# A change to a kernel

A Trainium2 kernel in raw Bass. Each change is traced through the code before it is run; then its result is given, and at the end why.

## The inputs

The reference program's inputs, by name, type and shape:

~~~text
x: float32 [6250, 256]
src: int32 [100000]
dst: int32 [100000]
L0_gnn_W: float32 [256, 256]
L0_gnn_a_l: float32 [1, 4, 64]
L0_gnn_a_r: float32 [1, 4, 64]
L0_ffn_W_gat: float32 [256, 16]
L0_ffn_att_src: float32 [4, 4]
L0_ffn_att_dst: float32 [4, 4]
L0_ffn_b_gat: float32 [16]
L0_ffn_ln_gamma: float32 [16]
L0_ffn_ln_beta: float32 [16]
L0_ffn_W1: float32 [4, 256, 512]
L0_ffn_b1: float32 [4, 512]
L0_ffn_W2: float32 [4, 512, 256]
L0_ffn_b2: float32 [4, 256]
L0_ffn_edge_index: int32 [2, 131072]
~~~

## The kernel

This version passes the check below. Parts that the changes do not touch are left out, as marked.

~~~python
import numpy as np
from contextlib import ExitStack
import concourse.bass as bass
from concourse import mybir
from concourse.alu_op_type import AluOpType as ALU
F32 = mybir.dt.float32
F16 = mybir.dt.float16
BF16 = mybir.dt.bfloat16
I32 = mybir.dt.int32
F32R = mybir.dt.float32r
ACT = mybir.ActivationFunctionType
AX_X = mybir.AxisListType.X
P = 128
LANE_BITS = 7
HEADS = 4
# ... lines 16 to 23 left out
LAST_CODE = 2.0 - 2.0 ** -10
NOWHERE = 1 << 20
# ... lines 26 to 31 stand in the diff
    def step(self, ins):
        ins.then_inc(self.sem, 1)
        self.n += 1
        return self.base + self.n
    def wait(self, value=None):
        self.eng.wait_ge(self.sem, self.base + self.n if value is None else value)
    def enter(self, r, per_round):
        self.before, self.per_round = self.base + self.n, per_round
# ... lines 40 to 53 left out
SLOT_BITS = 17
SLOTS = 1 << (SLOT_BITS - LANE_BITS)
# ... lines 56 to 64 left out
def runs_of(bits, *layouts):
    out = []
    for b in sorted(bits, key=layouts[0].get, reverse=True):
        steps = [lay[b] for lay in layouts]
# ... lines 69 to 73 left out
def pairs(buf, offset, dims):
# ... lines 75 to 81 left out
    turn, up, down, first, second = [], [], [], 0, da
# ... lines 83 to 85 left out
        first, second = da, 0
# ... lines 87 to 104 left out
        self.buf = [sb("code", [P, SLOTS]), sb("spare", [P, SLOTS])]
        self.half = sb("half", [P, SLOTS // 2])
# ... lines 107 to 110 left out
    def sync(self, sp):
        sp.dma_start(self.key[:, :], self.key_dram.rearrange("(p j) -> p j", p=self.rows)).then_inc(self.s_load, 16)
        sp.dma_start(self.val[:, :], self.val_dram.rearrange("(p j) -> p j", p=self.rows)).then_inc(self.s_load, 16)
# ... lines 114 to 131 left out
    def short_levels(self, v, levels, after=None):
# ... lines 133 to 189 left out
        for at in range(8):
# ... lines 191 to 204 left out
    def tensor(self, pe, first):
        with pe.Fori(first, LONG) as n:
            self.turn_over(pe, n)
            self.turn_back(pe, n)
# ... lines 209 to 214 left out
        self.col, self.newrun = sb("col", [P, J], I32), sb("newrun", [P, J], BF16)
# ... lines 216 to 229 left out
        self.n, self.many = sb("n", [P, T, 2]), sb("many", [P, T])
        self.first, self.last = sb("first", [P, T + 1]), sb("last", [P, T])
        self.count, self.none, self.before_t = sb("count", [P, T]), sb("none", [P, T]), sb("before_t", [P, T])
        self.spare_t = sb("spare_t", [P, T])
        self.shift, self.corner = sb("shift", [P, P]), sb("corner", [P, P])
# ... lines 235 to 271 left out
        for part, mask in enumerate((((1 << bits) - 1) << (COL_BITS + LANE_BITS), (P - 1) << COL_BITS)):
# ... lines 273 to 284 left out
        for half in range(2):
# ... lines 286 to 291 left out
        for half in range(2):
# ... lines 293 to 317 left out
        t, q, at = self.t, self.q, slice(lo, hi)
# ... lines 319 to 328 left out
        t, q, at = self.t, self.q, slice(lo, hi)
# ... lines 330 to 343 left out
        self.index, self.J, self.q, self.c, self.code = index, index.J, q, c, order.out
# ... lines 345 to 359 left out
        code = self.code[:, :].bitcast(I32)
# ... lines 361 to 444 left out
    def sync(self, sp):
        sp.wait_ge(self.s_zero, 32)
        sp.wait_ge(self.s_set, 16 * self.runs.T)
        sp.dma_start(self.seed[:, :, :], self.starts.rearrange("(p j) h -> p j h", p=P)).then_inc(self.s_seed, 16)
    def vector(self, v):
        q = self.q
        q.eng = v
        v.wait_ge(self.s_row0, 16)
        v.wait_ge(self.s_seed, 16)
        q.step(v.tensor_copy(self.seed[:, 0, :], self.row0[:, :]))
        q.wait()
        for h in range(HEADS):
            q.step(v.tensor_tensor_scan(self.seed[:, :, h], self.runs.newrun[:, :], self.seed[:, :, h], -BIG, ALU.add, ALU.max))
        q.wait()
class Attend:
    RING = 3
    def __init__(self, nc, top, q, ctx, tag, runs, own_edge, carry, table, D, unit, picked):
        def sb(name, s, dt=F32):
            return ctx.enter_context(nc.sbuf_tensor(f"{tag}_{name}", s, dt))
        def sem(name):
            return top.new(f"{tag}_{name}")
        J, U, W = runs.J, unit, D + 2 * HEADS
        assert J % U == 0
        self.runs, self.own_edge, self.table, self.D, self.U, self.W, self.J = runs, own_edge, table, D, U, W, J
        self.units, self.F, self.picked = J // U, D // HEADS, picked
# ... lines 470 to 472 left out
        self.ring = [sb(f"ring{i}", [P, U, W]) for i in range(self.RING)]
        self.score, self.high = sb("score", [P, HEADS, U]), [sb(f"high{i}", [P, HEADS, U + 1]) for i in range(2)]
        self.drop = sb("drop", [P, 2, HEADS, U])
        self.factor = ctx.enter_context(nc.psum_tensor(f"{tag}_factor", [P, 2, HEADS, U], F32))
# ... lines 477 to 496 stand in the diff
        sp.dma_start(self.sums[rows:rows + 1, :], self.nothing[:, :]).then_inc(self.s_nothing, 16)
        for u in range(self.units):
# ... lines 499 to 506 stand in the diff
    def begin_vector(self, v):
        U, q = self.U, self.q
        q.eng = v
        v.memset(self.nothing[:, 0:self.D + HEADS], 0.0).then_inc(self.s_blank, 1)
        v.memset(self.nothing[:, self.D + HEADS:self.W], -BIG).then_inc(self.s_blank, 1)
        q.step(v.memset(self.high[1][:, :, U:U + 1], -BIG))
        q.step(v.memset(self.carry[:, :], 0.0))
        q.step(v.memset(self.drop[:, :, :, :], 0.0))
        q.wait()
        v.sem_inc(self.s_drop, 1)
    def scores(self, v, u):
        U, D, F, W, runs, q = self.U, self.D, self.F, self.W, self.runs, self.q
        rows, z = self.ring[u % self.RING], u % self.RING
        high, prior = self.high[u % 2], self.high[1 - u % 2]
        new = runs.newrun[:, u * U:(u + 1) * U]
        v.wait_ge(self.s_rows[z], 16 * sum(U - self.picked[i] for i in range(z, u + 1, self.RING)))
        q.step(v.tensor_tensor(self.score[:, :, :], self.own_edge[:, :, u * U:(u + 1) * U],
# ... lines 524 to 526 left out
        q.step(v.scalar_tensor_tensor(out=self.score[:, :, :], in0=self.score[:, :, :], scalar=SLOPE,
                                      in1=self.score[:, :, :], op0=ALU.mult, op1=ALU.max))
# ... lines 529 to 539 left out
        v.sem_inc(self.s_drop, 1)
        q.step(v.tensor_copy(rows[:, :, D + HEADS:W], high[:, :, 1:U + 1].rearrange("p h u -> p u h")))
    def weigh(self, v, u):
        self.weigh_first(v, u)
        self.weigh_second(v, u)
    def weigh_first(self, v, u):
        U, D, F, q = self.U, self.D, self.F, self.q
        rows = self.ring[u % self.RING]
        q.eng = v
        v.wait_ge(self.s_exp, u + 2)
        weight, decay = self.factor[:, 0, :, :], self.factor[:, 1, :, :]
        n, step = HEADS, 1024 // D
        for a in range(0, U, step):
            b = min(a + step, U)
# ... lines 554 to 567 left out
    def weigh_second(self, v, u):
        q, rows = self.q, self.ring[u % self.RING]
        q.eng = v
        self.scan(v, u, self.D // 4, self.D)
        q.wait()
        v.tensor_copy(self.carry[:, :], rows[:, self.U - 1, :]).then_inc(self.s_scanned, 1)
        v.wait_ge(self.s_scanned, u + 1)
    def exponents(self, a, u):
# ... lines 576 to 583 stand in the diff
        def sem(name):
# ... lines 585 to 599 stand in the diff
        self.ps_rows = [ctx.enter_context(nc.psum_tensor(f"pick_rows{i}", [P, 512], F32)) for i in range(self.BANKS)]
        self.s_att, self.s_code, self.s_turned, self.s_codes = sem("att"), sem("code"), sem("turned"), sem("codes")
        self.s_node, self.s_hot = sem("node"), sem("hot")
        self.s_kept, self.s_done = sem("kept"), sem("done")
    def place(self, nc, ctx, temps):
        def sb(name, s, dt=F32):
            return ctx.enter_context(nc.sbuf_tensor(f"pick_{name}", s, dt))
        n, S, D = self.n, self.SPAN, self.D
# ... lines 608 to 610 left out
        self.code, self.whole, self.node, self.group = [temps[:, i * n:(i + 1) * n] for i in range(4)]
    def load(self, sp):
        sp.dma_start(self.att[:, :], self.att_dram.partition_broadcast(P)).then_inc(self.s_att, 16)
    def codes_vector(self, v):
        q, n, U, D, S, G = self.q, self.n, self.U, self.D, self.SPAN, self.G
        q.eng = v
        def do(ins):
            q.step(ins)
# ... lines 619 to 633 stand in the diff
        q.wait()
        do(v.tensor_scalar(self.group, self.tile[:, :], float(S), None, ALU.is_ge))
        for g in range(2, G):
            do(v.scalar_tensor_tensor(out=self.group, in0=self.tile[:, :], scalar=float(g * S), in1=self.group,
                                      op0=ALU.is_ge, op1=ALU.add))
        q.step(v.scalar_tensor_tensor(out=self.tile[:, :], in0=self.group, scalar=-float(S), in1=self.tile[:, :],
                                      op0=ALU.mult, op1=ALU.add))
        q.step(v.scalar_tensor_tensor(out=self.code, in0=self.group, scalar=float(P), in1=self.code,
                                      op0=ALU.mult, op1=ALU.add))
# ... lines 643 to 648 left out
    def table_vector(self, v, spare):
        q, T, D, S, G = self.q, self.T, self.D, self.SPAN, self.G
# ... lines 651 to 655 left out
        rest = spare[:, 0:size].rearrange("p (g d s) -> p g d s", g=G, s=S)
# ... lines 657 to 667 left out
        v.sem_inc(self.s_kept, self.BANKS)
# ... lines 669 to 671 left out
    def begin_tensor(self, pe, s_rows, batches):
        pe.wait_ge(self.s_code, 1)
        for i in range(self.n // self.ROUND):
            if i == 4:
                pe.wait_ge(s_rows, batches)
# ... lines 677 to 690 stand in the diff
            row = i * self.COLS + k
            last = pe.matmul(self.ps_node[:, k * P:(k + 1) * P], self.first[:, row:row + 1].to_broadcast([P, P]),
                             self.codes[:, bass.ds(at, P)], start=True, stop=True)
        return last
    def tensor(self, pe, r, slot):
        G, per = self.G, self.ROUND // self.COLS
        i, half = divmod(slot, 2)
        if half == 0:
            pe.wait_ge(self.s_hot, r * (per * G) + (i + 1) * G)
            self.nodes(pe, r * P + (i + 1) // per * P, (i + 1) % per)
        for k in range(2):
            pe.wait_ge(self.s_kept, r * self.ROUND + (slot * 2 + k + 1))
            last = self.column(pe, self.ps_rows[k], i % 2, half * 2 + k)
        return last
    def column(self, pe, bank, z, k):
        S, G, D = self.SPAN, self.G, self.D
        for g in range(G):
            for part in range(2):
# ... lines 709 to 736 stand in the diff
        q.eng = v
        chunk, half = divmod(slot, 2)
        u, first, many, i = self.chunk[chunk]
# ... lines 740 to 742 left out
        at = first + i * self.COLS + 2 * half
        if i == 0 and half == 0 and u >= att.RING:
            v.wait_ge(att.s_stored[u % att.RING], 16 * (u // att.RING))
        v.wait_ge(self.s_kept, self.BANKS + slot * 2 + 2)
# ... lines 747 to 756 left out
    def end_vector(self, v):
        v.sem_inc(self.s_done, 1)
class Collect:
    SPACE = (3 + 4 * HEADS) * P
    def __init__(self, nc, top, q, ctx, tag, runs, att, acc, c, space, psum=None, stored=(), patches=None, mended=None):
        def sb(name, s, dt=F32):
            return ctx.enter_context(nc.sbuf_tensor(f"{tag}_{name}", s, dt))
        def sem(name):
            return top.new(f"{tag}_{name}")
        def ps(name):
            return ctx.enter_context(nc.psum_tensor(f"{tag}_{name}", [P, 512], F32))
        self.runs, self.att, self.acc, self.c, self.stored = runs, att, acc, c, stored
# ... lines 769 to 774 left out
        self.spread = square(2 + 3 * HEADS, HEADS + 1)
# ... lines 776 to 779 left out
        self.q, self.s_spread, self.s_seen, self.s_gap = q, sem("spread"), sem("seen"), sem("gap")
        self.s_share, self.s_linked, self.s_turn, self.s_turned = sem("share"), sem("linked"), sem("turn"), sem("turned")
        self.s_sum, self.s_tail, self.s_two, self.s_scale = sem("sum"), sem("tail"), sem("two"), sem("scale")
# ... lines 783 to 786 left out
        runs, att = self.runs, self.att
# ... lines 788 to 802 left out
    def bring(self, g, t):
        g.indirect_dma_start(self.acc[:, t, :], None, self.att.sums,
                             bass.IndirectOffsetOnAxis(ap=self.runs.end_idx[:, t:t + 1], axis=0),
                             bounds_check=self.att.sums.shape[0] - 1, oob_is_err=False).then_inc(self.s_acc[t // BATCH], 16)
# ... lines 807 to 810 left out
        att, runs, c, D, q = self.att, self.runs, self.c, self.att.D, self.q
# ... lines 812 to 823 left out
        att, runs, c, D, F, W = self.att, self.runs, self.c, self.att.D, self.att.F, self.att.W
# ... lines 825 to 880 left out
        att, c, D, F = self.att, self.c, self.att.D, self.att.F
# ... lines 882 to 900 left out
        T, D = runs.T, att.D
# ... lines 902 to 905 left out
        self.s_hot, self.s_base, self.s_even = top.new(f"{tag}_hot"), top.new(f"{tag}_base"), top.new(f"{tag}_even")
        self.banks = [self.ps_high, self.ps_row, self.ps_turn, self.ps_sum]
        self.pairs = [(i, min(i + 2, BATCH)) for i in range(0, BATCH, 2)]
# ... lines 909 to 920 left out
        at = slice(g * BATCH, (g + 1) * BATCH)
# ... lines 922 to 929 left out
        D, F = self.att.D, self.att.F
# ... lines 931 to 940 left out
        (lo, hi), D = self.pairs[b], self.att.D
# ... lines 942 to 944 left out
        (lo, hi), D = self.pairs[b], self.att.D
# ... lines 946 to 955 left out
        T, D, DIM = n_tiles, w_dram.shape[1], x_dram.shape[1]
        K = DIM // P
        self.T, self.D, self.DIM, self.K, self.N, self.batches = T, D, DIM, K, x_dram.shape[0], T // BATCH
# ... lines 959 to 964 left out
        self.std, self.rstd, self.shift = sb("std", [P, T]), sb("rstd", [P, T]), sb("shift", [P, T])
# ... lines 966 to 972 left out
        N, full, D = self.N, self.N // P, self.D
# ... lines 974 to 987 left out
        q, D, K = self.q, self.D, self.K
# ... lines 989 to 1000 left out
    def statistics(self, v, g, meanwhile=None):
        q, at = self.q, slice(g * BATCH, (g + 1) * BATCH)
        mean, gap, var, std = self.mean[:, at], self.gap[:, at], self.var[:, at], self.std[:, at]
        rstd, shift, stats = self.rstd[:, at], self.shift[:, at], self.stats[:, at, :]
# ... lines 1005 to 1015 left out
        q.step(v.scalar_tensor_tensor(out=var, in0=gap, scalar=0.25, in1=var, op0=ALU.mult, op1=ALU.add))
# ... lines 1017 to 1023 left out
        q.step(v.scalar_tensor_tensor(out=shift, in0=mean, scalar=-0.5, in1=rstd, op0=ALU.mult, op1=ALU.mult))
# ... lines 1025 to 1052 left out
        self.psT, self.psH = [ps(f"psT{i}") for i in range(2)], [ps(f"psH{i}") for i in range(2)]
        self.s_tab, self.s_own, self.s_kept = [sem("tab0"), sem("tab1")], sem("own_tab"), sem("own_kept")
        self.total, self.negative, self.square = self.mean, self.gap, self.var
        self.junk, self.eps = sb("junk", [P, 4, self.DIM]), sb("eps", [P, 1])
        self.s_sum, self.s_negative, self.s_eps = sem("sum"), sem("negative"), sem("eps")
        assert self.AHEAD + sum(a + b for a, b in self.BESIDE) == self.T + 2
    def store(self, sp):
        for g in range(self.batches):
            at = slice(g * BATCH, (g + 1) * BATCH)
            sp.wait_ge(self.s_rows, (g + 1) * BATCH)
            sp.dma_start(self.table.rearrange("(t p) d -> p t d", p=P)[:, at, :], self.rows[:, g % 2, :, 0:self.D + HEADS])\
                .then_inc(self.s_tab[g % 2], 16)
        sp.wait_ge(self.s_kept, self.batches)
        sp.dma_start(self.own_table.rearrange("(t p) h -> p t h", p=P), self.own[:, :, :]).then_inc(self.s_own, 16)
        for z in range(2):
            sp.wait_ge(self.s_tab[z], 16 * len(range(z, self.batches, 2)))
        sp.wait_ge(self.s_own, 16)
    def gpsimd(self, g):
        for b in range(self.batches):
            g.wait_ge(self.s_rows, (b + 1) * BATCH)
            g.tensor_copy(self.own[:, b * BATCH:(b + 1) * BATCH, :], self.rows[:, b % 2, :, self.D + HEADS:])\
                .then_inc(self.s_kept, 1)
# ... lines 1075 to 1077 left out
        q, at = self.q, slice(g * BATCH, (g + 1) * BATCH)
# ... lines 1079 to 1086 left out
        at = slice(g * BATCH, (g + 1) * BATCH)
# ... lines 1088 to 1153 left out
        first = self.AHEAD + sum(a + b for a, b in self.BESIDE[:level])
# ... lines 1155 to 1162 left out
        self.col, self.acc, self.x_mid = col, col.acc, x_mid
        self.xnT, self.rows, self.table, self.own_table = xnT, rows, table, own_table
        self.recip = sb("recip", [P, self.T, HEADS])
        self.psT, self.psH = [ps(f"psT{i}") for i in range(2)], [ps(f"psH{i}") for i in range(2)]
        self.s_added, self.s_early, self.s_mid, self.s_tab = sem("added"), sem("stored_early"), sem("stored"), sem("table")
    def store(self, sp, ffn):
        TW = self.D + HEADS
# ... lines 1170 to 1214 left out
        K, TW = self.K, self.D + HEADS
# ... lines 1216 to 1236 left out
        K, W, col = self.K, self.D + 2 * HEADS, self.col
# ... lines 1238 to 1277 left out
class Experts:
    BT, LAG = 7, 5
    HALVES = ((0, 4), (4, 7))
    PAIRS = ((0, 2), (2, 4), (4, 6), (6, 7))
    def __init__(self, nc, ctx, xnT, w1_dram, b1_dram, w2_dram, b2_dram, n_tiles):
# ... lines 1283 to 1285 left out
        self.rounds = n_tiles // self.BT
# ... lines 1287 to 1294 left out
        self.psH = [ctx.enter_context(nc.psum_tensor(f"ffn_psH{i}", [P, 512], F32)) for i in range(2)]
        self.psY = [ctx.enter_context(nc.psum_tensor(f"ffn_psY{i}", [P, 512], F32)) for i in range(2)]
        self.STEPS = E * self.FT
        self.steps = self.rounds * self.STEPS
        assert self.FT == len(self.PAIRS)
        self.s_w, self.s_step, self.s_hidden, self.s_hid, self.s_prod = sem("w"), sem("step"), sem("hidden"), sem("hid_made"), sem("prod")
        self.s_kept, self.s_b2, self.s_w2 = [sem("kept0"), sem("kept1")], sem("b2"), sem("w2")
# ... lines 1302 to 1304 left out
        at = [sum(sizes[:i]) for i in range(len(sizes) + 1)]
# ... lines 1306 to 1309 left out
    def load_first(self, sp):
        E, K = self.E, self.K
# ... lines 1312 to 1316 left out
    def load_second(self, sp):
        E = self.E
# ... lines 1319 to 1322 left out
    def hidden(self, pe, r, s):
        FT, K, BT, HID, half = self.FT, self.K, self.BT, self.HID, self.BT * P // 2
        e, f = divmod(s, FT)
        for part in range(2):
            pe.wait_ge(self.s_hid, r * (2 * self.STEPS) + (2 * s + part + 1))
# ... lines 1328 to 1332 left out
    def product(self, pe, r, n):
        FT, DIM = self.FT, self.DIM
        e, j = divmod(n % self.STEPS, FT)
        lo, hi = self.PAIRS[j]
        pe.wait_ge(self.s_prod, r * self.STEPS + (n + 1))
        for t in range(lo, hi):
            for f in range(FT):
                last = pe.matmul(self.psY[j % 2][:, (t - lo) * DIM:(t - lo + 1) * DIM],
# ... lines 1341 to 1379 stand in the diff
        a.wait_ge(self.s_hidden, r * self.STEPS + (s + 1))
        for part in range(2):
            a.activation(self.hid[:, e % 2, f, part * half:(part + 1) * half], self.psH[part][:, 0:half],
                         ACT.Gelu, bias=self.b1[:, s:s + 1]).then_inc(self.s_hid, 1)
    def store(self, a, r, n):
        e, j = divmod(n % self.STEPS, self.FT)
        if j % 2:
            (lo, hi), s_kept = self.HALVES[j // 2], self.s_kept[j // 2]
            a.wait_ge(self.s_prod, r * self.STEPS + (n + 3))
            a.dma_start(self.products[bass.ds(r + n // self.STEPS, 1), :, e, lo:hi, :].rearrange("o p t d -> (o p) t d"),
                        self.prod[:, lo:hi, :]).then_inc(s_kept, 16)
    def all_kept(self, eng):
        for s_kept in self.s_kept:
            eng.wait_ge(s_kept, 16 * self.E * self.rounds + 16)
# ... lines 1394 to 1396 left out
    def add(self, v, n):
        e, j = n // self.FT, n % self.FT
        lo, hi = self.PAIRS[j]
        if j % 2 == 0:
            v.wait_ge(self.s_kept[j // 2], 16 * e + 16)
        v.tensor_tensor(self.prod[:, lo:hi, :], self.psY[j % 2][:, 0:(hi - lo) * self.DIM].rearrange("p (t d) -> p t d", d=self.DIM),
                        self.b2[:, e % self.E, :].unsqueeze(1).to_broadcast([P, hi - lo, self.DIM]), ALU.add)\
            .then_inc(self.s_prod, 1)
    def collect_psum(self):
        return [ps[:, :] for ps in self.psH + self.psY]
    def freed_by_scalar(self, pe):
        pe.wait_ge(self.s_hid, 2 * self.rounds * self.E * self.FT + 2)
class Mix:
    R = 3
    BY_PE, ORDER = (0, 1, 2, 4), (0, 1, 3, 2, 5, 4, 6)
    PAIRS = tuple((a, min(a + 2, BATCH)) for a in range(0, BATCH, 2))
    HALVES = ((0, 4), (4, BATCH))
    def __init__(self, nc, ctx, gates, ffn, x, space, x_dram, out_dram, ident, banks, diagonals):
        rounds, _, E, B, DIM = ffn.products.shape
# ... lines 1416 to 1418 left out
        self.ident, self.banks = ident, banks
        def sem(name):
            return ctx.enter_context(nc.semaphore(f"mix_{name}"))
# ... lines 1422 to 1434 left out
        self.s_ring = [[sem(f"ring{z}_{half}") for half in range(2)] for z in range(self.R)]
    def bring(self, eng, i, half):
        z, (lo, hi) = i % self.R, self.HALVES[half]
        for e in range(self.E):
# ... lines 1439 to 1454 stand in the diff
            for half, (lo, hi) in enumerate(self.HALVES):
                if before in self.BY_PE:
                    sp.wait_ge(self.s_tile, self.BY_PE.index(before) * BATCH + hi)
                else:
                    sp.wait_ge(self.s_v, self.done[before] - self.E * (BATCH - hi))
                self.bring(sp, i, half)
# ... lines 1461 to 1472 left out
    def tensor(self, pe):
        E, DIM = self.E, self.DIM
# ... lines 1475 to 1489 left out
    def add(self, v, i):
        n = self.BY_PE.index(i)
        v.wait_ge(self.s_in, 16)
        for j, (lo, hi) in enumerate(self.PAIRS):
            v.wait_ge(self.s_tile, n * BATCH + hi)
            x = self.x[:, i * BATCH + lo:i * BATCH + hi, :]
            v.tensor_tensor(x, self.bank(n, j)[:, 0:(hi - lo) * self.DIM].rearrange("p (t d) -> p t d", d=self.DIM), x, ALU.add)\
                .then_inc(self.s_v, 1)
    def store(self, a, i):
        B, full = BATCH, self.N // P
        a.wait_ge(self.s_v, self.done[i])
        lo, hi = i * B, min((i + 1) * B, full)
        a.dma_start(self.out_dram[lo * P:hi * P, :].rearrange("(t p) d -> p t d", p=P), self.x[:, lo:hi, :])\
            .then_inc(self.s_out, 16)
# ... lines 1504 to 1508 left out
    def weigh(self, v, i):
        B, E, z = BATCH, self.E, i % self.R
        first = self.done[i] - E * B
        v.wait_ge(self.s_in, 16)
        for half, (lo, hi) in enumerate(self.HALVES):
            self.brought(v, i, half)
            self.weigh_half(v, i, z, first + E * lo, lo, hi)
# ... lines 1516 to 1530 left out
    for op, step in ((ALU.is_lt, -1.0), (ALU.is_ge, 1.0)):
# ... lines 1532 to 1545 left out
        self.steps = -(-edges // (LIVE * CHAINS))
        self.M, self.T, self.chunks = self.steps * LIVE, n_tiles, self.steps * CHAINS
        self.slots = self.M * CHAINS
        self.rows = P * self.chunks
        M, T = self.M, n_tiles
        self.col, self.end_lane = sb("col", [P, self.chunks + CHAINS], I32), sb("end_lane", [P, self.chunks], F16)
# ... lines 1552 to 1745 left out
    def tensor(self, pe):
        ranks = self.ranks
        pe.wait_ge(self.s_colf, 1)
        self.turn_index(pe, 0, self.colf.rearrange("p (k l) -> p k l", k=self.index.steps))
        ranks.begin_rows(pe)
        batches = self.index.T // BATCH
        for t in range(self.index.T):
            ranks.rows(pe, 0, 0, t)
            b, k = divmod(t, BATCH)
            if t == 0:
                ranks.count_past(pe)
            elif b and k == 1:
                ranks.nexts(pe, b - 1, (b - 1) * BATCH, b * BATCH)
        ranks.nexts(pe, batches - 1, (batches - 1) * BATCH, self.index.T)
        pe.wait_ge(self.s_ends, 1)
        self.turn_index(pe, 1, self.end)
# ... lines 1762 to 1833 left out
        def store(r, first, z, b):
            sp.wait_ge(self.s_out, r * (GROUPS * per) + ((first * GROUPS + z) * per + 1 + (b + 1) * NP + 2))
            sp.dma_start(sums[:, bass.ds(r * CHAINS + (first * CHAINS + z * WIDE + b * SUB), SUB), :],
                         self.ring[z][:, b * SUB:(b + 1) * SUB, :]).then_inc(self.s_stored[z][b], 16)
# ... lines 1838 to 1901 left out
    def weigh(self, a, n, z):
        TW, W = self.TW, self.W
        a.wait_ge(self.s_drop, n(GROUPS, z + 1))
        a.activation(self.both[:, 0:HEADS, :], self.drop[:, :, :], ACT.Exp).then_inc(self.s_exp, 1)
        a.wait_ge(self.s_back, n(GROUPS, z + 1))
        a.activation(self.ring[z][:, :, TW:W], self.highest, ACT.Copy).then_inc(self.s_out, 1)
# ... lines 1908 to 2065 left out
    def begin(self, v):
        self.q = Steps(v, self.s_v)
        self.q.step(v.memset(self.earlier[:, :, :], 0.0))
        self.q.wait()
        for a in range(1, self.E):
            self.q.step(v.memset(self.earlier[:, a, 0:a], 1.0))
        self.q.wait()
# ... lines 2073 to 2150 left out
def gnn_moe_kernel(nc, x_dram, src, dst, W, a_l, a_r, W_gat, att_src, att_dst, b_gat, ln_gamma, ln_beta, W1, b1, W2,
# ... lines 2152 to 2162 left out
    with ExitStack() as ctx:
# ... lines 2164 to 2247 left out
        with ExitStack() as stage:
# ... lines 2249 to 2256 left out
            with nc.Block() as block:
# ... lines 2258 to 2339 left out
                def _(v):
# ... lines 2341 to 2386 left out
        with ExitStack() as second:
# ... lines 2388 to 2390 left out
            spread = Spread(nc, sems, q, second, "at2", runs, rows2[:, :, TW2:TW2 + HEADS], own_table2, TW2 + HEADS)
            with ExitStack() as stage:
# ... lines 2393 to 2400 left out
                pick = Pick(nc, stage, q, runs, rows2, att_src,
                            own[:, :, :].rearrange("p t h -> p (t h)"), c["each16"][:, :, :].rearrange("p a b -> p (a b)"),
                            c, D2, UNIT2)
                att = Attend(nc, sems, q, stage, "at2", runs, own_edge, carry, table2, D2, UNIT2, pick.counts)
# ... lines 2405 to 2411 left out
                with ExitStack() as brief:
                    ffn.place(nc, brief)
                    pick.place(nc, brief, ffn.hid_space)
                space = sb("late_space", [P, Mix.R * BATCH * W1.shape[0] * DIM], where=stage)
                mix = Mix(nc, stage, gates, ffn, xnT[:, :, :].rearrange("p k n -> p (k n)").rearrange("p (t d) -> p t d", d=DIM),
# ... lines 2417 to 2424 stand in the diff
                        mid.load(sp)
                        pick.load(sp)
                        spread.clear_starts(sp)
# ... lines 2428 to 2434 stand in the diff
                    def _(g):
                        join.bring_tails(g)
                        behind = 4
                        for b in range(mid.batches + behind):
# ... lines 2439 to 2441 left out
                            if b >= behind:
                                g.wait_ge(mid.s_rows, b - behind + 1)
                                for t in range((b - behind) * BATCH, (b - behind + 1) * BATCH):
# ... lines 2445 to 2451 stand in the diff
                                col.patch(g)
                            col.bring(g, t)
                        col.all_brought(g)
                    @block.vector
                    def _(v):
# ... lines 2457 to 2464 left out
                        pick.codes_vector(v)
                        att.begin_vector(v)
                        v.wait_ge(mid.s_rows, mid.batches)
# ... lines 2468 to 2517 stand in the diff
                        col.begin_vector(v)
                        col.vector(v)
                        gates.vector(v, 0)
                        v.sem_inc(mix.s_gates, 1)
                        gates.vector(v, 1)
                        v.sem_inc(mix.s_gates, 1)
                        for i in Mix.ORDER:
                            if i in Mix.BY_PE:
                                mix.add(v, i)
                            else:
# ... lines 2528 to 2538 stand in the diff
                        a.wait_ge(mid.s_early, 16 * mid.EARLY)
# ... lines 2540 to 2550 stand in the diff
                        mix.diagonals(a, 0, 0, 1)
                        gates.self_weights(a, 1)
                        mix.diagonals(a, 1, 0, 0)
# ... lines 2554 to 2564 left out
                        mix.end(a)
                    @block.tensor
                    def _(pe):
# ... lines 2568 to 2580 stand in the diff
    import concourse.bacc as _bacc
    from concourse.bass_utils import run_bass_kernel_spmd as _run
# ... lines 2583 to 2597 left out
~~~

## The check

Each version is built for the chip and then run in the instruction-level simulator with its race detector on. The run must end, and the outputs must be finite and agree with the reference within bounds. A version can fail by a data race, a semaphore race, a deadlock, NaN or inf, wrong values, a read of memory that it has not written, or a refusal by the build. The simulator fills memory that was never written with NaN and refuses most reads of bytes that still belong to an earlier tile.

## Change 1, to the kernel above

~~~diff
--- before.py
+++ after.py
@@ -26,6 +26,7 @@
 EVENLY = (0, 112), (112, 127)
 BATCH = 7
 HALF_BITS = 12
+FIRST_UNIT = 12
 class Steps:
     def __init__(self, eng, sem, base=0):
         self.eng, self.sem, self.base, self.n = eng, sem, base, 0
@@ -477,20 +478,17 @@
         self.s_rows = [sem(f"rows{i}") for i in range(self.RING)]
         self.s_stored = [sem(f"stored{i}") for i in range(self.RING)]
         self.q, self.s_drop, self.s_exp, self.s_scanned = q, sem("drop"), sem("exp"), sem("scanned")
-    def gpsimd(self, g, s_step, steps, paced):
-        U, TW, many = self.U, self.D + HEADS, (self.U - self.picked[1]) // steps
+    def gpsimd(self, g):
+        U, TW = self.U, self.D + HEADS
         for u in range(self.units):
             z = u % self.RING
             if u >= self.RING:
                 g.wait_ge(self.s_stored[z], 16 * (u // self.RING))
             for k in range(U - self.picked[u]):
-                at = u * steps + k // many - (2 if u == 0 else 0)
-                if k % many == 0 and u < paced and at > 0:
-                    g.wait_ge(s_step, at)
                 g.indirect_dma_start(self.ring[z][:, k, 0:TW], None, self.table,
                                      bass.IndirectOffsetOnAxis(ap=self.runs.col[:, u * U + k:u * U + k + 1], axis=0))\
                     .then_inc(self.s_rows[z], 16)
-    def sync(self, sp, meanwhile, early):
+    def sync(self, sp):
         U, rows = self.U, P * self.J
         sums = self.sums[0:rows, :].rearrange("(p j) w -> p j w", p=P)
         sp.wait_ge(self.s_blank, 2)
@@ -499,8 +497,6 @@
             z = u % self.RING
             sp.wait_ge(self.s_scanned, u + 1)
             sp.dma_start(sums[:, u * U:(u + 1) * U, :], self.ring[z][:, :, :]).then_inc(self.s_stored[z], 16)
-            if u + 1 == early:
-                meanwhile()
         for z in range(self.RING):
             sp.wait_ge(self.s_stored[z], 16 * len(range(z, self.units, self.RING)))
         sp.wait_ge(self.s_nothing, 16)
@@ -576,8 +572,9 @@
         a.wait_ge(self.s_drop, u + 2)
         a.activation(self.factor[:, :, :, :], self.drop[:, :, :, :], ACT.Exp).then_inc(self.s_exp, 1)
 class Pick:
-    COLS, SPAN, BANKS, ROUND = 4, 25, 2, 32
-    PER_UNIT, MORE, LAST = 16, 8, 24
+    COLS, SPAN, BANKS, ROUND = 4, 25, 2, 40
+    SLOTS = ROUND // 2
+    FEW, MANY, PAIRS = 16, 20, 6
     def __init__(self, nc, ctx, q, runs, rows, att_dram, kept, codes, c, D, unit):
         def sb(name, s, dt=F32):
             return ctx.enter_context(nc.sbuf_tensor(f"pick_{name}", s, dt))
@@ -585,15 +582,11 @@
             return ctx.enter_context(nc.semaphore(f"pick_{name}"))
         self.units, self.U, self.D, self.T = runs.J // unit, unit, D, runs.T
         self.q, self.runs, self.rows, self.att_dram, self.c = q, runs, rows, att_dram, c
-        last = self.units - 1
-        self.stretches = [(u, unit - self.PER_UNIT, self.PER_UNIT) for u in range(1, last)] + \
-            [(last - 1, unit - self.PER_UNIT - self.MORE, self.MORE), (last, unit - self.LAST, self.LAST)]
-        self.chunk = [(u, first, many, i) for u, first, many in self.stretches for i in range(many // self.COLS)]
-        self.counts = [sum(many for w, _, many in self.stretches if w == u) for u in range(self.units)]
+        self.counts = [self.MANY if u % 2 and u < 2 * self.PAIRS else self.FEW for u in range(self.units)]
+        self.chunk = [(u, unit - many, many, i) for u, many in enumerate(self.counts) for i in range(many // self.COLS)]
         self.n, self.chunks = sum(self.counts), len(self.chunk)
-        self.early = (last - 1) * self.PER_UNIT
         self.G, S = -(-self.T // self.SPAN), self.SPAN
-        assert self.n == self.chunks * self.COLS == 8 * self.ROUND and self.early % self.ROUND == 0
+        assert self.n == self.chunks * self.COLS and self.n % self.ROUND == 0 and self.n // self.ROUND < 8
         self.lane, self.att, self.first = kept[:, 0:self.G], kept[:, self.G:self.G + D], sb("first", [P, self.ROUND], F16)
         self.codes = codes
         self.ps_node = ctx.enter_context(nc.psum_tensor("pick_node", [P, 512], F32))
@@ -619,15 +612,14 @@
             q.wait()
         col = self.runs.col[:, :].rearrange("p (u k) -> p u k", k=U)
         whole, node = self.whole.bitcast(I32), self.node.bitcast(I32)
+        both, pairs = self.FEW + self.MANY, self.PAIRS
         for to, shift, mask in ((whole, LANE_BITS, (1 << (COL_BITS - LANE_BITS)) - 1), (node, 0, P - 1)):
-            q.step(v.tensor_scalar(to[:, 0:self.early].rearrange("p (u k) -> p u k", k=self.PER_UNIT),
-                                   col[:, 1:self.units - 1, U - self.PER_UNIT:U], shift, mask,
-                                   ALU.logical_shift_right, ALU.bitwise_and))
-            at = self.early
-            for u, first, many in self.stretches[self.units - 2:]:
-                q.step(v.tensor_scalar(to[:, at:at + many], col[:, u, first:first + many], shift, mask,
-                                       ALU.logical_shift_right, ALU.bitwise_and))
-                at += many
+            paired = to[:, 0:pairs * both].rearrange("p (u k) -> p u k", k=both)
+            rest = to[:, pairs * both:n].rearrange("p (u k) -> p u k", k=self.FEW)
+            for out, code in ((paired[:, :, 0:self.FEW], col[:, 0:2 * pairs:2, U - self.FEW:U]),
+                              (paired[:, :, self.FEW:both], col[:, 1:2 * pairs:2, U - self.MANY:U]),
+                              (rest, col[:, 2 * pairs:self.units, U - self.FEW:U])):
+                q.step(v.tensor_scalar(out, code, shift, mask, ALU.logical_shift_right, ALU.bitwise_and))
         q.wait()
         q.step(v.tensor_copy(self.tile[:, :], whole))
         q.step(v.tensor_copy(self.code, node))
@@ -677,14 +669,14 @@
             lo, hi = i * self.ROUND, (i + 1) * self.ROUND
             last = pe.transpose(self.ps_rows[i // 4][0:self.ROUND, i % 4 * P:(i % 4 + 1) * P], self.code[:, lo:hi],
                                 self.c["ident"][:, :])
-            if i % 4 == 3:
+            if i in (3, self.n // self.ROUND - 1):
                 last.then_inc(self.s_turned, 1)
         pe.wait_ge(self.s_codes, 2)
         self.nodes(pe, 0, 0).then_inc(self.s_node, 1)
     def begin_scalar(self, a):
-        for i in range(2):
+        for i, many in enumerate((4, self.n // self.ROUND - 4)):
             a.wait_ge(self.s_turned, i + 1)
-            a.activation(self.codes[0:self.ROUND, i * 512:(i + 1) * 512], self.ps_rows[i][0:self.ROUND, :], ACT.Copy)\
+            a.activation(self.codes[0:self.ROUND, i * 512:i * 512 + many * P], self.ps_rows[i][0:self.ROUND, 0:many * P], ACT.Copy)\
                 .then_inc(self.s_codes, 1)
     def nodes(self, pe, at, i):
         for k in range(self.COLS):
@@ -709,28 +701,20 @@
                 last = pe.matmul(bank[:, 0:S * D], self.hot[z][:, g, k * P:(k + 1) * P], self.table[:, part, g, :],
                                  start=(g == 0 and part == 0), stop=(g == G - 1 and part == 1))
         return last
-    def late_tensor(self, pe, chunk, banks, first):
-        G, per = self.G, self.ROUND // self.COLS
-        pe.wait_ge(self.s_hot, (chunk + 1) * G)
-        if chunk + 1 < self.chunks:
-            self.nodes(pe, (chunk + 1) // per * P, (chunk + 1) % per)
-        for k in range(self.COLS):
-            n = chunk * self.COLS + k
-            if not first or k < self.BANKS:
-                pe.wait_ge(self.s_kept, self.BANKS + n - (self.BANKS if first else self.COLS) + 1)
-            last = self.column(pe, banks[k], chunk % 2, k)
-        return last
     def hots(self, v, chunk):
         for g in range(self.G):
             v.tensor_scalar(self.hot[chunk % 2][:, g, :], self.ps_node[:, :], self.lane[:, g:g + 1], None, ALU.is_equal)\
                 .then_inc(self.s_hot, 1)
-    def take(self, v, slot, banks):
+    def slots(self, s):
+        first = s + s // 4
+        return range(first, first + 1 + (s % 4 == 3))
+    def take(self, v, slot):
         S, D = self.SPAN, self.D
         tiles = self.c["iota16"][:, 0:S].unsqueeze(1).to_broadcast([P, D, S])
         for k in range(2):
             n = slot * 2 + k
             v.scalar_tensor_tensor(out=self.prod[:, k, :, :], in0=tiles, scalar=self.tile[:, n:n + 1],
-                                   in1=banks[k][:, 0:S * D].rearrange("p (d s) -> p d s", d=D),
+                                   in1=self.ps_rows[k][:, 0:S * D].rearrange("p (d s) -> p d s", d=D),
                                    op0=ALU.is_equal, op1=ALU.mult).then_inc(self.s_kept, 1)
     def put(self, v, att, slot):
         q, D = self.q, self.D
@@ -1341,39 +1325,43 @@
                                  self.hid[:, e % 2, f, t * P:(t + 1) * P], self.w2[:, e * FT + f, :],
                                  start=(f == 0), stop=(f == FT - 1))
         return last
-    def tensor(self, pe, picks):
+    def tensor(self, pe, pick):
+        def picks(r, slot):
+            pick.tensor(pe, r, slot).then_inc(self.s_step, 1)
         pe.wait_ge(self.s_w, 16 * (self.K + 1))
         for s in range(self.STEPS):
+            slots = pick.slots(s)
             if s == self.LAG:
                 pe.wait_ge(self.s_w2, 16)
             if s >= self.LAG:
                 self.product(pe, 0, s - self.LAG)
+            for slot in slots[:-1]:
+                picks(0, slot)
             self.hidden(pe, 0, s).then_inc(self.s_hidden, 1)
-            picks(0, s).then_inc(self.s_step, 1)
+            picks(0, slots[-1])
         with pe.Fori(1, self.rounds) as r:
             for s in range(self.STEPS):
+                slots = pick.slots(s)
                 self.product(pe, r, s - self.LAG)
-                picks(r, s).then_inc(self.s_step, 1)
+                picks(r, slots[0])
                 self.hidden(pe, r, s).then_inc(self.s_hidden, 1)
+                for slot in slots[1:]:
+                    picks(r, slot)
     def end_tensor(self, pe, s):
         if s == self.LAG - 4:
             self.freed_by_scalar(pe)
-        self.product(pe, self.rounds, s - self.LAG)
+        self.product(pe, self.rounds, s - self.LAG).then_inc(self.s_step, 1)
     def scalar(self, a, beside):
         a.sem_inc(self.s_hid, 2)
         for s_kept in self.s_kept:
             a.sem_inc(s_kept, 16)
         a.wait_ge(self.s_w, 16 * (self.K + 1))
-        for s in range(self.STEPS):
-            self.activate(a, 0, s)
-            beside(0, s)
-            if s > self.LAG:
-                self.store(a, 0, s - self.LAG - 1)
-        with a.Fori(1, self.rounds) as r:
+        for r in range(self.rounds):
             for s in range(self.STEPS):
                 self.activate(a, r, s)
-                beside(r, s)
-                self.store(a, r, s - self.LAG - 1)
+                if r or s > self.LAG:
+                    self.store(a, r, s - self.LAG - 1)
+                beside(r * self.STEPS + s)
     def activate(self, a, r, s):
         half = self.BT * P // 2
         e, f = divmod(s, self.FT)
@@ -1439,16 +1427,13 @@
             eng.dma_start(self.ring[z][:, lo:hi, e, :], self.products[i, :, e, lo:hi, :]).then_inc(self.s_ring[z][half], 16)
     def brought(self, eng, i, half):
         eng.wait_ge(self.s_ring[i % self.R][half], 16 * self.E * (i // self.R + 1))
-    def begin(self, sp, ffn):
+    def begin(self, sp, ffn, s_done):
         ffn.all_kept(sp)
+        sp.wait_ge(s_done, 1)
         sp.dma_start(self.x[:, :, :], self.x_dram).then_inc(self.s_in, 16)
-        for i in range(self.R - 1):
+        for i in range(self.R):
             for half in range(2):
                 self.bring(sp, i, half)
-    def fill(self, a, s_done):
-        a.wait_ge(s_done, 1)
-        for half in range(2):
-            self.bring(a, self.R - 1, half)
     def sync(self, sp):
         for i in range(self.R, self.batches):
             before = i - self.R
@@ -2417,8 +2402,13 @@
                           space, x1, out_dram, c["ident"],
                           pick.ps_rows + [pick.ps_node, att.factor[:, :, :, :].rearrange("p a h u -> p (a h u)")] + ffn.psH + ffn.psY,
                           [ring[:, :, :].rearrange("p u w -> p (u w)") for ring in att.ring])
-                late_banks, slots = pick.ps_rows + ffn.psH, ffn.steps + ffn.LAG + 1
-                assert slots % 2 == 0 and slots < 2 * pick.chunks
+                assert pick.n == pick.ROUND * ffn.rounds and pick.slots(ffn.STEPS - 1)[-1] == pick.SLOTS - 1
+                placed = {}
+                for u in range(att.units - 1):
+                    at = FIRST_UNIT + u * (ffn.steps - FIRST_UNIT - 4) // (att.units - 2)
+                    at += at % 4 == 3
+                    placed[u] = (at,) + ((at + 1, at + 2), (at + 1, at + 3), (at + 2, at + 3))[at % 4]
+                scored, begun, ended = [{steps[n]: u for u, steps in placed.items()} for n in range(3)]
                 with nc.Block() as block:
                     @block.sync
                     def _(sp):
@@ -2428,7 +2418,8 @@
                         mid.store(sp, ffn)
                         gates.load(sp)
                         spread.sync(sp)
-                        att.sync(sp, lambda: mix.begin(sp, ffn), ffn.rounds * 2)
+                        att.sync(sp)
+                        mix.begin(sp, ffn, pick.s_done)
                         col.mend(sp)
                         mix.sync(sp)
                     @block.gpsimd
@@ -2445,7 +2436,7 @@
                                     spread.set_starts(g, t)
                         g.wait_ge(mid.s_tab, 32 * mid.batches)
                         spread.first_rows(g)
-                        att.gpsimd(g, ffn.s_step, ffn.STEPS // 2, ffn.rounds * 2)
+                        att.gpsimd(g)
                         col.bring_tails(g)
                         for t in range(T):
                             if t == 2 * BATCH:
@@ -2468,50 +2459,31 @@
                         v.wait_ge(mid.s_mid, 16 * (mid.batches - mid.EARLY))
                         pick.table_vector(v, ffn.prod_space)
                         ffn.begin_vector(v)
-                        def step(i):
-                            v.wait_ge(ffn.s_step, i + 1)
-                            pick.take(v, i, pick.ps_rows)
-                            if 0 <= i - ffn.LAG < ffn.steps:
+                        def picked(slot):
+                            v.wait_ge(ffn.s_step, slot + 1)
+                            pick.take(v, slot)
+                        for i in range(ffn.steps):
+                            r, s = divmod(i, ffn.STEPS)
+                            first, *more = [r * pick.SLOTS + slot for slot in pick.slots(s)]
+                            picked(first)
+                            if i >= ffn.LAG:
                                 ffn.add(v, i - ffn.LAG)
-                            pick.put(v, att, i)
-                        def late_chunk(c):
-                            v.wait_ge(ffn.s_step, slots + c - slots // 2 + 1)
-                            for half in range(2):
-                                pick.take(v, 2 * c + half, late_banks[2 * half:2 * half + 2])
-                                pick.put(v, att, 2 * c + half)
-                        for r in range(ffn.rounds):
-                            for s in range(ffn.STEPS):
-                                step(r * ffn.STEPS + s)
-                                if r and s == 3:
-                                    att.scores(v, 2 * r - 1)
-                                if r and s == 5:
-                                    att.weigh_first(v, 2 * r - 1)
-                                if r and s == 6:
-                                    att.weigh_second(v, 2 * r - 1)
-                                if r == 0 and s == 9:
-                                    spread.vector(v)
-                                if s == 10:
-                                    att.scores(v, 2 * r)
-                                if s == 11:
-                                    att.weigh_first(v, 2 * r)
-                                if s == 13:
-                                    att.weigh_second(v, 2 * r)
+                            pick.put(v, att, first)
+                            if i == FIRST_UNIT - 1:
+                                spread.vector(v)
+                            if i in scored:
+                                att.scores(v, scored[i])
+                            if i in begun:
+                                att.weigh_first(v, begun[i])
+                            if i in ended:
+                                att.weigh_second(v, ended[i])
+                            for slot in more:
+                                picked(slot)
+                                pick.put(v, att, slot)
+                        for i in range(ffn.LAG):
+                            v.wait_ge(ffn.s_step, ffn.rounds * pick.SLOTS + i + 1)
+                            ffn.add(v, ffn.steps + i - ffn.LAG)
                         last = att.units - 1
-                        for i in range(ffn.steps, slots):
-                            step(i)
-                            if i == ffn.steps:
-                                att.scores(v, last - 2)
-                            if i == ffn.steps + 2:
-                                att.weigh_first(v, last - 2)
-                            if i == ffn.steps + 3:
-                                att.weigh_second(v, last - 2)
-                        chunks = range(slots // 2, pick.chunks)
-                        for c in chunks:
-                            late_chunk(c)
-                            if c == chunks[1]:
-                                att.scores(v, last - 1)
-                            if c == chunks[2]:
-                                att.weigh(v, last - 1)
                         pick.end_vector(v)
                         att.scores(v, last)
                         att.weigh(v, last)
@@ -2528,11 +2500,9 @@
                                 mix.weigh(v, i)
                     @block.scalar
                     def _(a):
-                        def beside(r, s):
-                            if s == 4:
-                                att.exponents(a, r * 2 - 1)
-                            if s == 11:
-                                att.exponents(a, r * 2)
+                        def beside(i):
+                            if i in scored:
+                                att.exponents(a, scored[i])
                         join.scalar(a)
                         mid.scalar(a)
                         pick.begin_scalar(a)
@@ -2540,11 +2510,7 @@
                         ffn.scalar(a, beside)
                         for i in range(ffn.steps, ffn.steps + ffn.LAG + 1):
                             ffn.store(a, 0, i - ffn.LAG - 1)
-                            if i == ffn.steps + 1:
-                                att.exponents(a, att.units - 3)
-                        for u in range(att.units - 2, att.units):
-                            att.exponents(a, u)
-                        mix.fill(a, pick.s_done)
+                        att.exponents(a, att.units - 1)
                         col.scalar(a)
                         gates.scalar(a, 0)
                         mix.diagonals(a, 0, 0, 0)
@@ -2568,13 +2534,9 @@
                         join.tensor(pe)
                         mid.tensor(pe)
                         pick.begin_tensor(pe, mid.s_rows, mid.batches)
-                        ffn.tensor(pe, lambda r, s: pick.tensor(pe, r, s))
-                        for s in range(slots - ffn.steps):
-                            if s < ffn.LAG:
-                                ffn.end_tensor(pe, s)
-                            pick.tensor(pe, ffn.rounds, s).then_inc(ffn.s_step, 1)
-                        for c in range(slots // 2, pick.chunks):
-                            pick.late_tensor(pe, c, late_banks, c == slots // 2).then_inc(ffn.s_step, 1)
+                        ffn.tensor(pe, pick)
+                        for s in range(ffn.LAG):
+                            ffn.end_tensor(pe, s)
                         col.tensor(pe)
                         mix.tensor(pe)
 def kernel(**inputs):
~~~

### Trace

1. Hunks in order.
- `FIRST_UNIT = 12` is new.
- `Attend.gpsimd` loses the `s_step` pacing; `sync` loses `meanwhile`.
- `Pick`: `ROUND` 32 to 40, `SLOTS` 20, new `counts`, `chunk`; unit 0 is now picked.
- `codes_vector`: three views into `whole`, `node`.
- `begin_tensor`, `begin_scalar`: `s_turned`, second copy narrower, 40 partitions of `codes`.
- `late_tensor` removed; `slots` added; `take` reads `ps_rows`.
- `Experts.tensor`: 20 picks a round; `end_tensor` increments `s_step`; `scalar` unrolled, `beside` after `store`.
- `Mix.begin` waits on `s_done`, brings three rings; `fill` removed.
- Main block: `placed` schedule, new loops on all engines.

2. Sizes. The old assert gives n = 256 = (units−2)·16 + 8 + 24, so units = 16. The old code has `last - 2` = 13 following unit 2r = 12, so rounds = 7. New n = 6·20 + 10·16 = 280 = 7·40, 70 chunks, 140 slots. The last assert needs `slots(STEPS-1)[-1]` = 19: slots(15) = range(18, 20), so STEPS = 16, steps = 112. Slots per step: 0,1,2,(3,4),5,6,7,(8,9),…,(18,19). Both asserts hold.

3. `codes_vector`: `paired` is 6×36 = 216 columns, `rest` 64 = 4×16, matching the unit order 16,20,…,16. Transposes i = 0..6: `ps_rows[0]` four blocks, `ps_rows[1]` three; the second copy reads 384 columns and fills `codes` to 896. `nodes` prefetches chunk i+1 at `r*P + (i+1)//10*P`; for r = 6, i = 9 that reads columns 896..1023, which `begin_scalar` no longer writes. `codes` is `c["each16"]`; its writer is left out. The result of that prefetch is unused if the left-out lines of `put` skip chunk 70, and the old code had 8 rounds with a guard. This stays open as a possible G.

4. Pick counters. `s_hot` wait: r·10·G + (i+1)·G = (chunk+1)·G. `s_kept` wait: r·40 + 2·slot + k + 1, with 2 preloaded, so global slot n needs take of slot n−1, column k. Vector `picked(slot)` waits `s_step ≥ slot+1`; PE increments once per slot, 140 in all, then five from `end_tensor`, matched by `140 + i + 1`. Counts agree.

5. Does `s_step` for `first` cover `product`? In rounds ≥ 1 product precedes `picks(slots[0])`. In round 0, s = 7: product, pick 8, hidden, pick 9; first = 8. The Trainium skill, "TensorE: Matmul & The Clock Gate", states matmuls complete in program order, so `ffn.add` reads a finished `psY`.

6. Schedule. at = 12 + u·96//14: u=0:12, 1:18, 2:25, 3:32, 4:39→40, 5:46, 6:53, 7:60, 8:66, 9:73, 10:80, 11:87→88, 12:94, 13:101, 14:108. For at%4 = 0: begun at+1, ended at+2; for 1: at+1, at+3; for 2: at+2, at+3. Unit 14 ends at 110, below 112.

7. Are a unit's picked columns put before its scores? Unit u ends at slot: u0 8, u1 18, u2 26, u3 36, u13 124, u14 132, u15 140 (exclusive). Step i's first slot is i + i//4: step 12 → 15, 18 → 22, 25 → 31, 32 → 40, 101 → 126, 108 → 135. Each is at or past the unit's end, so puts precede scores.

8. Ring reuse. `put` at a unit's first slot waits `s_stored[u%3] ≥ 16*(u//3)`, needing unit u−3 ended earlier on vector. Unit 3 starts at slot 26, step 21; unit 0 ended at 14. Unit 4 starts at slot 36, step 29; unit 1 ended 21. Unit 5: slot 44 = 35 + 8 + 1, the second slot of step 35; unit 2 ended 28. Unit 6: slot 54, step 43; unit 3 ended 34. Unit 12: slot 108, step 87 (87+21); unit 9 ended 76. Unit 15: slot 132, step 106; unit 12 ended 97. No cycle. The GpSimd gather waits the same `s_stored` and writes columns below `U - picked`, disjoint from `put`.

9. Removed pacing. The gathers of units 0..2 now start straight after `mid.s_tab` and `first_rows`. The rings are `stage` tensors; `table2` is covered by `g.wait_ge(mid.s_tab, ...)`. Unit 0 had no wait at k = 0 before (`at > 0` false); rings 1 and 2 lose theirs. `brief` space goes to `space`, not the rings. Unit 0's puts into ring 0 start at step 0 after `table_vector`. No printed earlier user of those ring bytes appears in this block.

10. Scalar against vector. At step i scalar runs `activate(i)` (needs hidden i), `store(n = i−6 local)` needing `s_prod ≥ (i−6)+3` = i−3; with 2 preloaded (product 0 in round 0 waits ≥ 1, and bank reuse is two back), that is add(i−6), done at vector step i−1. Then `exponents` waits for scores at vector step i. Vector step i needs pick `first(i)`. With at%4 ≠ 3, in round 0 that pick follows hidden(i), which needs activate(i−1): done. `weigh_first` at step at+1 needs the exponents, available after activate(at), hidden(at), which follows pick first(at), needing take of the slot before. No cycle. `ffn.add` at step i for even j waits on `s_kept` from the store of product i−5−3 at most, issued at scalar step i−2, which lies before any exponent the vector has not yet scored.

11. `hid` reuse: product waits on `s_prod` only; the gelu for product n, up to step 4e+3, is covered by hidden waits: product at s = 4e+5 follows hidden(4e+4), which waits `s_hid ≥ 2s+part+1` with 2 preloaded, activate(s−1). Unchanged in order. With r now a Python int, `bass.ds(r + n // STEPS, 1)` gets r=1, n=−5 → 0, as before.

12. Tail. `end_tensor` s=1 has `freed_by_scalar`. Product 107+s waits add two back; vector waits `s_step` 141+i. Scalar stores i−6 for i = 112..117 need adds 106..111, made before `scores(15)`; `exponents(15)` comes after them. In order.

13. `mix.begin` runs after `att.sync`, waits `all_kept` and `s_done`. `space` overlaps `hid`, `prod`, `hot`, `table`: last PE reads end with the last product, whose add precedes `s_done`; `s_done` is a `sem_inc`, placed after `add` 111 with no wait. That add writes `prod`, and its store is counted in `all_kept`. `put` writes use `q` waits (left out), and `att.sync` has waited for `s_scanned` 16. `x` overwrites `xnT`, read by hidden, finished before the adds. Closed. `col.mend` follows without a new dependency.

14. `ps_node` prefetch at the last chunk: written after `s_hot ≥ 70G`, later used by `mix.tensor` on PE. No vector conflict unless `put` reads it for chunk 70.

15. Weighing. Counts and orders close. The remaining risks are the prefetch at `codes[:, 896:1024]`, probably earlier-written `each16` bytes with an unused result, and space growth from `first` and n-wide tiles, whose total cannot be formed. The riskiest new access, the ring-2 `bring` into `space`, is closed by `ffn.all_kept(sp)` and `sp.wait_ge(s_done, 1)`. The forecast is a pass.

Verdict before the run: it passes the check (chance of passing: 66 in 100).

### Result

The version deadlocked.

~~~text
DeadlockException: Deadlock detected!
simulate(): machine quiescent with 54 timeline(s) still parked — deadlock:
  core 0 I-11590: parked on SemWait { wait: SyncWait { sync_type: semaphore, id: 180, ant_name: Some("at2_exp"), wait_mode: sem_ge_imm, wait_value: Some(2), wait_reg: None }, receive_overhead_ns: 7 }
  core 0 I-14103: parked on SemWait { wait: SyncWait { sync_type: semaphore, id: 156, ant_name: Some("ffn_hidden"), wait_mode: sem_ge_imm, wait_value: Some(16), wait_reg: None }, receive_overhead_ns: 8 }
[cut]
~~~

## Trying a fix

`at2_exp` is `att.s_exp`. A wait for 2 is `v.wait_ge(self.s_exp, u + 2)` in `weigh_first` for unit 0, at vector step 13. The count is one ahead of the unit, yet the new `beside` issues only `exponents` for units in `scored`. The removed `if s == 4: att.exponents(a, r * 2 - 1)` also ran in round 0 as `exponents(a, -1)`, answering the `sem_inc` of `begin_vector`. Without it `exponents(a, 0)` leaves the count at 1. The vector stops with slot 16 taken; PE needs slot 17 taken before pick 18, which precedes `hidden(15)`, so scalar parks on `ffn_hidden` 16. A repair can supply that first increment. Restoring it at step 4 keeps its old place; lowering the wait would instead leave the count's meaning different for any left-out wait.

~~~diff
--- before.py
+++ after.py
@@ -2502,4 +2502,6 @@
                     def _(a):
                         def beside(i):
+                            if i == 4:
+                                att.exponents(a, -1)
                             if i in scored:
                                 att.exponents(a, scored[i])
~~~

The call waits for `s_drop` 1, given in `begin_vector` before vector step 0, so it cannot block. It brings `s_exp` to 1, and `exponents(a, u)` then gives `u + 2` for all 16 units. Both writes of `factor` precede the vector's first read, and no space is added. The remaining risk is a second fault behind this one, such as the last prefetch of `codes` or a race among the reordered picks and stores; their printed counts close. Chance of passing: 80 in 100.

The patched version passed the check.

The pass confirms that the missing first increment of `s_exp` caused the deadlock: no second fault showed, so the feared hidden one, the last prefetch of `codes` included, raised nothing in the check. The patch cures the fault. It restores one removed call at its old place, and the new schedule stays whole. The remark on "any left-out wait" is a precaution about lines not shown, on which the cure does not rest. The simulator's pass settles nothing about a chip.

## Why change 1 failed

The rule comes from the code: a wait value must not exceed the increments that have arrived or can still arrive while the waiting engine stands still. In the passing kernel the call for unit −1 supplied the extra increment that `v.wait_ge(self.s_exp, u + 2)` counts. In the failing version the next increment needs `scores(1)` at step 18, later on the same vector stream.

A chip would hang too (not run): the Trainium skill, "Debugging Trainium Hangs", names unsatisfiable semaphore waits as a cause of hangs.

The trace in hindsight. Step 10 went wrong: "`weigh_first` at step at+1 needs the exponents, available after activate(at)". It checked the order of the calls and assumed that `exponents(u)` meets the wait of `weigh_first(u)`, without counting `s_exp`. Its clause that `hidden(at)` follows pick `first(at)` also fails in round 0, where `picks(0, slots[-1])` comes after `self.hidden(pe, 0, s)` at the steps in `placed`; that slip has no part in the deadlock. Step 1 folded the `beside` hunk of the main block into "new loops on all engines", which is also inexact, since the sync and GpSimd streams get no new loop. So no step listed the increment lost with the removed lines.

The printed code showed it. The old code made 17 calls, for units −1 to 15, and the failing version makes 16, while unit 15 waits for 17. Step 15's "Counts and orders close" is therefore false, and the tail of step 12 is never reached.

The figures of steps 2 and 6 to 8 recount correctly. The prefetch of `codes` columns 896 to 1023 from step 3 stands unchanged in the patched version, where the check raised nothing.

To carry over. When a change rewrites the loop that calls a routine holding a `then_inc`, evaluate the old call's index on its first trip and count the calls before and after. An offset such as `u + 2` in an untouched wait may rest on a priming call at index −1.
